# A change to a kernel

A Trainium2 kernel in raw Bass for eight cores. Each change is traced through the code before it is run; then its result is given, and at the end why.

## The inputs

From the reference program:

~~~python
kernel_name = 'mk_seq_preln_d1_jaxref_2048_523892'
def setup_inputs(seed: int = 0):
    np.random.seed(seed)
    _w = jnp.asarray
    def _L0_attn_setup():
        import jax, jax.numpy as jnp
        import numpy as np
        DIM = 2048
        N_HEAD = 16
        HEAD_DIM = DIM // N_HEAD
        key = jax.random.key(seed)
        k1, k2, k3 = jax.random.split(key, 3)
        B, N = (8, 4096)
        x = jax.random.normal(k1, (B, N, DIM), dtype=jnp.float32)
        w_qkv = jax.random.normal(k2, (3 * DIM, DIM), dtype=jnp.float32) * DIM ** (-0.5)
        w_proj = jax.random.normal(k3, (DIM, DIM), dtype=jnp.float32) * DIM ** (-0.5)
        return {'x': x, 'w_qkv': w_qkv, 'w_proj': w_proj}
    _L0_attn_in = _L0_attn_setup()
    def _L0_ffn_setup():
        import jax, jax.numpy as jnp
        import numpy as np
        LHS_BITS = 8
        RHS_BITS = 8
        def fake_quant(x, bits, axes):
            qmax = 2.0 ** (bits - 1) - 1.0
            amax = jnp.max(jnp.abs(x), axis=axes, keepdims=True)
            scale = jnp.where(amax > 0, amax / qmax, jnp.ones_like(amax))
            q = jnp.clip(jnp.round(x / scale), -qmax, qmax) * scale
            return x + jax.lax.stop_gradient(q - x)
        key = jax.random.key(seed)
        k1, k2, k3 = jax.random.split(key, 3)
        B, S, D, F = (4, 2048, 2048, 2048)
        x = jax.random.normal(k1, (B, S, D), dtype=jnp.float32)
        kernel = jax.random.normal(k2, (D, F), dtype=jnp.float32) * (1.0 / np.sqrt(D))
        bias = jax.random.normal(k3, (F,), dtype=jnp.float32) * 0.02
        return {'x': x, 'kernel': kernel, 'bias': bias}
    _L0_ffn_in = _L0_ffn_setup()
    _d = {
        "L0_attn_x": _L0_attn_in["x"],
        "L0_attn_w_qkv": _L0_attn_in["w_qkv"],
        "L0_attn_w_proj": _L0_attn_in["w_proj"],
        "L0_ffn_kernel": _L0_ffn_in["kernel"],
        "L0_ffn_bias": _L0_ffn_in["bias"],
    }
    _x0 = _d["L0_attn_x"]
    _d["L0_attn_x"] = jax.random.normal(jax.random.fold_in(jax.random.key(seed), 1), (1, 8192, 2048), dtype=_x0.dtype)
    del _x0
    return _d
~~~

## The kernel

This version passes the check below. Parts that the changes do not touch are left out, as marked.

~~~python
import numpy as np
import ml_dtypes
import concourse.bass as bass
import concourse.mybir as mybir
from concourse.bass_utils import run_bass_kernel_spmd
# ... lines 6 to 12 stand in the diff
NL, D, H, HD, E = 1024, 2048, 16, 128, 6144
NT, NC, NE, NG = 8, 16, 48, 32
SCALE = float(HD) ** -0.5
EPS = 1e-5
# ... lines 17 to 33 stand in the diff
NS = Y0 + 32
YORD = ([(k, u) for u in range(4) for k in range(2)]
        + [(k, u) for k in range(2, NT) for u in range(4)])
YIDX = {ku: y for y, ku in enumerate(YORD)}
# ... lines 38 to 102 stand in the diff
    xqT = A("xqT", [128, 16384], BF16, offset=32768)
    yI = A("yI", [128, 16384], I16, offset=32768)
    xr = A("xr", [128, 16384], F32, offset=65536)
    kq = [A(f"kq{u}", [128, 8192], BF16,
            offset=16384 if u == 0 else 131072 + 16384 * (u - 1))
# ... lines 108 to 117 stand in the diff
    C_BN2 = [48, 72]
    C_MV = [96 + 2 * t for t in range(8)]
    C_RS = [112 + t for t in range(8)]
    C_NB = [120 + t for t in range(8)]
# ... lines 122 to 126 left out
    C_NMU = [212 + t for t in range(8)]
# ... lines 128 to 130 left out
    C_RR = [244 + t for t in range(8)]
# ... lines 132 to 134 left out
    C_RY = [276 + t for t in range(8)]
# ... lines 136 to 142 stand in the diff
            sems[name] = nc.semaphore(name).__enter__()
            cnt[name] = 0
        return sems[name]
    def inc(instr, name, k=1):
        h = S_(name)
        instr.then_inc(h, k)
        cnt[name] += k
        return (name, cnt[name])
    def wt(eng, handle):
        eng.wait_ge(S_(handle[0]), handle[1])
# ... lines 153 to 167 left out
    def qkv_dst(e, h):
        T = (qT, kT, vT)[e // 16]
        return T.rearrange("p (x i t) -> p i x t", x=512, i=16, t=2)[
            :, e % 16, 256 * h:256 * h + 256, :]
# ... lines 172 to 177 left out
    def piece_dst(t, i):
        n0 = 128 * (t % 4) + 32 * i
        return aT.rearrange("p (h c n) -> p h c n", h=2, c=NC)[:, 1, :, n0:n0 + 32]
    def piece_cols(t):
# ... lines 182 to 187 stand in the diff
        else:
            eng.wait_ge(S_("qEvS"), j // 2 + 1)
    with nc.Block() as blk:
        @blk.sync
        def _(sync):
            for t in range(NT):
                inc(sync.dma_start(xbuf[t][:, :],
                                   d_xatt[128 * t:128 * (t + 1), :]),
                    f"xL{t}", 16)
# ... lines 197 to 229 stand in the diff
                    V8[b % 2].rearrange("p (c n) -> p c n", c=NC),
                    vT[:, 2048 * b:2048 * (b + 1)]), f"vT{b}", 16)
            def l_transpose(b):
                sync.wait_ge(S_("lQ"), 2 * b + 2)
# ... lines 234 to 248 stand in the diff
                    sync.wait_ge(S_("yRg"), 1)
                inc(sync.dma_start(
                    d_out[128 * k:128 * (k + 1), :].rearrange(
# ... lines 252 to 258 stand in the diff
            l_transpose(1)
            v_transpose(7)
            l_transpose(2)
            sync.wait_ge(S_("tO"), NG)
# ... lines 263 to 272 stand in the diff
            out_store(1)
# ... lines 274 to 285 left out
            sync.wait_ge(S_("oS"), 16 * (NT + 4))
# ... lines 287 to 295 stand in the diff
                                     2048 * i:2048 * (i + 1)]),
                    f"wpL{u}", 16)
# ... lines 298 to 306 left out
            def rstd4(t):
                g.wait_ge(S_("aVar"), t + 1)
                _, m2, rs, nb = piece_cols(t)
                h = inc(g.tensor_tensor(rs, m2[:, :, 1],
                                        cc(C_NHALF).broadcast_to([128, 4]),
# ... lines 312 to 346 stand in the diff
            h = inc(g.tensor_scalar(tt[k % 3][:, 1024:2048], y_int(k)[:, 1024:2048],
                                    cc(C_SY[k]), None, ALU.mult), "gS")
# ... lines 349 to 351 left out
        def _(s):
            def norm(t):
                s.wait_ge(S_("aRs"), 2 * t + 2)
                inc(s.activation(abuf[t % 4][:, :], xbuf[t][:, :], AF.Identity,
                                 bias=cc(C_NB[t]), scale=cc(C_RS[t])), "aN")
            def norm4(t):
                s.wait_ge(S_("aRs4"), 2 * (t - VT) + 2)
                s.wait_ge(S_("aT"), 2 * (t - 3))
                _, _, rs, nb = piece_cols(t)
                for i in range(4):
                    cs = slice(512 * i, 512 * (i + 1))
                    inc(s.activation(abuf[t % 4][:, cs], xbuf[t][:, cs], AF.Identity,
                                     bias=nb[:, i:i + 1], scale=rs[:, i:i + 1]), "aN4")
            def at_evac(t):
                s.wait_ge(S_("aT"), 2 * t + 2)
                src = pH[1][:, :].rearrange("p (c n) -> p c n", c=8)
                inc(s.copy(at_dst(t, 1), src), "aEvS")
# ... lines 369 to 388 stand in the diff
                    s.wait_ge(S_("vTr"), g - 1)
                for j in range(4):
                    cs = slice(128 * j, 128 * (j + 1))
# ... lines 392 to 394 left out
                inc(i, "sEx")
# ... lines 396 to 402 stand in the diff
                           neg[:, :].unsqueeze(1).broadcast_to([128, 4, 128])), "sMk")
# ... lines 404 to 412 left out
            def l_center(b, h):
                cs = slice(1024 * h, 1024 * (h + 1))
# ... lines 415 to 448 left out
            q_evac(2)
# ... lines 450 to 463 stand in the diff
                b, r = (sl - L0) // LP, (sl - L0) % LP
                if 0 <= b < NT:
# ... lines 466 to 485 left out
            s.wait_ge(S_("yS"), NT)
# ... lines 487 to 491 left out
        def _(v):
# ... lines 493 to 507 left out
            def norm(t):
                v.wait_ge(S_("aRs"), t + 5)
                v.wait_ge(S_("aT"), 2 * (t - 3))
# ... lines 511 to 547 left out
            def at_evac(t, both=False):
                v.wait_ge(S_("aT"), 2 * t + 1)
                src = pH[0][:, :].rearrange("p (c n) -> p c n", c=8)
                inc(v.tensor_copy(at_dst(t, 0), src), "aEvV")
                if both:
                    v.wait_ge(S_("aT"), 2 * t + 2)
                    src = pH[1][:, :].rearrange("p (c n) -> p c n", c=8)
                    inc(v.tensor_copy(at_dst(t, 1), src), "aEvS")
# ... lines 556 to 563 stand in the diff
                else:
                    inc(v.tensor_copy(qkv_dst(e, h), qkv_src(j)), "qEvV")
# ... lines 566 to 570 left out
            def bias_quant():
                v.wait_ge(S_("bL"), 16)
                h = inc(v.reduce_max(cc(C_KA), bia[:, :], AX.X,
                                     apply_absolute_value=True), "vS")
                wt(v, h)
                h = scale_of(cc(C_KA), cc(C_KS), cc(C_KR), "vS")
                wt(v, h)
                h = inc(v.tensor_scalar(bia[:, :], bia[:, :],
                                        cc(C_KR), MAGIC, ALU.mult, ALU.add),
                        "vS")
# ... lines 581 to 591 stand in the diff
                h = inc(v.tensor_reduce(
                    kSm[:, 0:4], kMT.rearrange("p (j n) -> p j n", j=4), AX.X,
                    ALU.max), "vS")
                wt(v, h)
                for q in range(1, 4):
                    h = inc(v.tensor_copy(kSm[0:32, 4 * q:4 * q + 4],
                                          kSm[32 * q:32 * q + 32, 0:4]), "vS")
                wt(v, h)
                h = inc(v.tensor_reduce(
                    kSm[0:32, 16:20],
                    kSm[0:32, 0:16].rearrange("p (q j) -> p j q", q=4), AX.X,
                    ALU.max), "vS")
                wt(v, h)
                h = inc(v.tensor_scalar(kSm[0:32, 20:24], kSm[0:32, 16:20], Q,
                                        GUARD, ALU.mult, ALU.max), "vS")
                wt(v, h)
                h = inc(v.reciprocal(kSm[0:32, 24:28], kSm[0:32, 20:24]), "vS")
                wt(v, h)
                for q in range(1, 4):
                    h = inc(v.tensor_copy(kSm[32 * q:32 * q + 32, 20:28],
                                          kSm[0:32, 20:28]), "vS")
                wt(v, h)
                h = inc(v.tensor_copy(
                    kE.rearrange("p (j n) -> p j n", j=8),
# ... lines 616 to 636 stand in the diff
                    cc(C_NM[g % 2], 4),
                    pF[3 + g % 2].rearrange("p (j n) -> p j n", j=4), AX.X,
                    ALU.max, negate=True), "vMx")
            def a_recip(g):
# ... lines 641 to 643 left out
                inc(v.reciprocal(cc(C_RD[g % 2], 4), cc(C_DEN[g % 2], 4)),
# ... lines 645 to 650 stand in the diff
            def p_evac(b, u):
                v.wait_ge(S_("pMM"), 4 * b + u + 1)
# ... lines 653 to 680 left out
            def l_quant(b, h):
                cs = slice(1024 * h, 1024 * (h + 1))
# ... lines 683 to 687 left out
            def y_evac(k, u):
                y = YIDX[(k, u)]
                v.wait_ge(S_("yMM"), y + 1)
# ... lines 691 to 703 stand in the diff
                scale_of(cc(C_YM[k % 2]), cc(C_SY[k]), cc(C_RY[k]), "yS")
# ... lines 705 to 734 left out
# ... lines 735 to 752 stand in the diff
# ... lines 753 to 762 left out
# ... lines 763 to 770 stand in the diff
                            h_y0 = inc(v.reduce_max(
                                cc(C_YM[k % 2] + 1), tt[k % 3][:, 0:1024], AX.X),
# ... lines 773 to 796 left out
            for h2, (f0, f1) in enumerate(LASTF):
                if h2 == 2:
# ... lines 799 to 802 left out
                    h_y4 = inc(v.tensor_scalar(cc(C_YM[k % 2]), cc(C_YM[k % 2]), Q,
                                               GUARD, ALU.mult, ALU.max), "vS")
                v.wait_ge(S_("yMM"), 4 * NT + h2)
# ... lines 806 to 812 stand in the diff
# ... lines 813 to 830 left out
        def _(tn):
            def a_transpose(t):
                tn.wait_ge(S_("aN"), t + 1)
                for hb in range(2):
# ... lines 835 to 841 left out
                    inc(tr, "aT")
            def q_part(j, c0, c1):
# ... lines 844 to 855 stand in the diff
                if c1 == NC:
# ... lines 857 to 863 stand in the diff
# ... lines 864 to 867 left out
# ... lines 868 to 885 stand in the diff
                    c0 = 512 * g + 128 * j
                    mm = tn.matmul(out, qT[:, c0:c0 + 128], kT[:, c0:c0 + 128],
                                   start=False, stop=True, skip_group_check=True)
                inc(mm, "tS")
            def av(g):
# ... lines 891 to 895 left out
                for j in range(4):
                    cs = slice(128 * j, 128 * (j + 1))
# ... lines 898 to 902 left out
            def p_part(b, u, c0, c1):
                f = P0 + 4 * b + u
                if c0 == 0:
# ... lines 906 to 909 left out
                    if f - 3 < P0:
                        wait_job_evac(tn, NQ + f - 3)
# ... lines 912 to 923 left out
            def y_part(k, u, c0, c1):
                y = YIDX[(k, u)]
                if c0 == 0:
                    if u == 0:
                        tn.wait_ge(S_(f"lT{k}"), 16)
                    if k == 0:
                        tn.wait_ge(S_(f"kqL{u}"), 16)
# ... lines 931 to 936 left out
                    if y >= 4:
                        tn.wait_ge(S_("yEv"), y - 3)
# ... lines 939 to 947 left out
            def y_last():
                k, u = NT - 1, 3
                w = kq[u].rearrange("p (f c n) -> p c f n", f=4, c=NC, n=128)
                for h, (f0, f1) in enumerate(LASTF):
                    if h == 0:
                        tn.wait_ge(S_("yEv"), 4 * NT - 4)
# ... lines 954 to 997 left out
# ... lines 998 to 1004 stand in the diff
# ... lines 1005 to 1021 left out
def _host_inputs(L0_attn_x, L0_attn_w_qkv, L0_attn_w_proj, L0_ffn_kernel,
# ... lines 1023 to 1029 left out
    Wk = np.asarray(L0_ffn_kernel, dtype=np.float32).reshape(NC, 128, NC, 128)
# ... lines 1031 to 1037 stand in the diff
    neg = m.astype(BF)
# ... lines 1039 to 1073 left out
~~~

## The check

Each version is built for the chip and then run in the instruction-level simulator with its race detector on. The run must end, and the outputs must be finite and agree with the reference within bounds. A version can fail by a data race, a semaphore race, a deadlock, NaN or inf, wrong values, a read of memory that it has not written, or a refusal by the build. The simulator fills memory that was never written with NaN and refuses most reads of bytes that still belong to an earlier tile.

## Change 1, to the kernel above

~~~diff
--- before.py
+++ after.py
@@ -6,7 +6,9 @@
 BF = ml_dtypes.bfloat16
 F32 = mybir.dt.float32
 BF16 = mybir.dt.bfloat16
+F16 = mybir.dt.float16
 I16 = mybir.dt.int16
+I8 = mybir.dt.int8
 AF = mybir.ActivationFunctionType
 ALU = mybir.AluOpType
 AX = mybir.AxisListType
@@ -17,17 +19,17 @@
 GUARD = 1e-30
 Q = 1.0 / 127.0
 MAGIC = 12582912.0
-NW = 6
-HEADE = 4
-TAILE = NW
-PREP0, PREPN = 8, 4
+NW, NX = 6, 4
+HEADE, SE0, NP = 4, 6, 18
+TAILE = NE - SE0 - 2 * NP
 VT = 6
 JOBS = ([(e, 0) for e in range(HEADE)] + [(e, 1) for e in range(HEADE)]
-        + [(e, h) for e in range(HEADE, NE - TAILE) for h in range(2)]
+        + [(e, h) for e in range(HEADE, SE0) for h in range(2)]
         + [(e, 0) for e in range(NE - TAILE, NE)]
         + [(e, 1) for e in range(NE - TAILE, NE)])
 NJ = len(JOBS)
 JIDX = {jb: j for j, jb in enumerate(JOBS)}
+NH = 2 * SE0
 NQ = NJ - TAILE
 P0 = TAILE
 Y0 = P0 + 32
@@ -38,65 +40,90 @@
 L0, LP = P0 + 5, 6
 LASTF = ((0, 2), (2, 3), (3, 4))
 LASTC = ((1536, 1792), (1792, 2048), (0, 512), (512, 1024), (1024, 1536))
-WP_WITH = {20: (0, 0), 23: (0, 1), 26: (1, 0), 29: (1, 1), 41: (0, 2), 42: (0, 3),
-           43: (1, 2), 44: (1, 3), 45: (2, 0), 46: (2, 1), 47: (2, 2)}
 SLOTB = (0, 1, 5)
 def _qbank(j):
-    if j == 10:
-        return 5
     if j >= NQ:
         return SLOTB[(j - NQ) % 3]
-    return j % 5 if j < NQ - 10 else j % 3
+    if j >= NH:
+        return (j - NH) % 3
+    return {10: 5, 11: 3}.get(j, j % 5)
 QBANK = [_qbank(j) for j in range(NJ)]
 QPREV = [max([i for i in range(j) if QBANK[i] == QBANK[j]], default=None)
          for j in range(NJ)]
+def wslot(e):
+    if e < NW:
+        return e
+    if e < NW + NX:
+        return e
+    return (e - NW - NX) % NW
+def wcount(e):
+    return 16 * (1 + sum(wslot(i) == wslot(e) for i in range(e)))
+def prod(p, m):
+    if p == 0 and m in (2, 5):
+        return 1 if m == 2 else 2
+    if m in (2, 5):
+        return 7 * p - 5 + (4 if m == 2 else 5)
+    o = {1: 1, 4: 2, 3: 3, 7: 6, 6: 7}[m]
+    if p == NP - 1 and m in (7, 6):
+        o -= 2
+    return 2 + 7 * p + o
+def panel_steps(p):
+    return (0, 1) if p < 2 else (1 + (p % 3 == 0) + (p % 6 == 1), 1)
 def build_program():
-    nc = bass.Bass("TRN2", target_bir_lowering=False)
+    nc = bass.Bass("TRN2", target_bir_lowering=False,
+                   dynamic_dma_scratch_size=8192)
     d_xatt = nc.dram_tensor("x_att", [NL, D], F32, kind="ExternalInput").ap()
     d_xres = nc.dram_tensor("x_res", [NL, D], F32, kind="ExternalInput").ap()
     d_wqkv = nc.dram_tensor("wqkv", [128 * NE, D], F32, kind="ExternalInput").ap()
     d_wp = nc.dram_tensor("wp", [512, 8192], F32, kind="ExternalInput").ap()
     d_wk = nc.dram_tensor("wk", [D, D], F32, kind="ExternalInput").ap()
     d_bias = nc.dram_tensor("bias", [1, D], F32, kind="ExternalInput").ap()
-    d_ident = nc.dram_tensor("ident", [128, 128], BF16, kind="ExternalInput").ap()
+    d_ident = nc.dram_tensor("ident", [128, 128], F16, kind="ExternalInput").ap()
     d_neg = nc.dram_tensor("neg", [128, 128], BF16, kind="ExternalInput").ap()
     d_out = nc.dram_tensor("out", [NL, D], F32, kind="ExternalOutput").ap()
-    d_kq = nc.dram_tensor("kq_spill", [512, 8192], BF16).ap()
+    d_kq = nc.dram_tensor("kq_spill", [512, 8192], I8).ap()
+    d_ks = nc.dram_tensor("ks_spill", [1, D], F32).ap()
     d_bq = nc.dram_tensor("bq_spill", [1, D], F32).ap()
-    BASE = 16640
+    BASE = 8448
     def A(name, shape, dt, offset):
         return nc.alloc_sbuf_tensor_at(name, shape, dt, offset=BASE + offset)
-    aT = A("aT", [128, 16384], BF16, offset=0)
+    aT = A("aT", [128, 16384], F16, offset=0)
     qT = A("qT", [128, 16384], BF16, offset=32768)
     kT = A("kT", [128, 16384], BF16, offset=65536)
     vT = A("vT", [128, 16384], BF16, offset=98304)
     wpq = [A(f"wpq{u}", [128, 8192], BF16,
-             offset=131072 + 16384 * u) for u in range(4)]
-    wqb = [A(f"wqb{i}", [128, 2048], BF16, offset=180224 + 4096 * i)
-           for i in range(NW)]
+             offset=131072 + 16384 * u if u < 3 else 188416) for u in range(4)]
+    wqb = [A(f"wqb{i}", [128, 2048], BF16,
+             offset=180224 + 4096 * i if i < NW else 98304 + 4096 * (i - NW))
+           for i in range(NW + NX)]
+    sA = {m: A(f"sA{m}", [128, 4096], F16, offset=o)
+          for m, o in ((1, 131072), (6, 139264), (7, 147456))}
+    wS = {m: A(f"wS{m}", [128, 1024], BF16, offset=o)
+          for m, o in ((2, 155648), (5, 157696), (6, 159744), (7, 161792),
+                       (1, 208896))}
+    part = [A(f"part{i}", [128, 512], F32, offset=216800 + 2048 * i)
+            for i in range(2)]
     Ebuf = [A(f"Ebuf{i}", [128, 512], BF16, offset=204800 + 1024 * i)
             for i in range(2)]
     aTT = [A(f"aTT{i}", [128, 512], BF16, offset=206848 + 1024 * i)
            for i in range(2)]
-    ident = A("ident", [128, 128], BF16, offset=210944)
+    ident = A("ident", [128, 128], F16, offset=210944)
     neg = A("neg", [128, 128], BF16, offset=211200)
     cols = A("cols", [128, 312], F32, offset=211456)
     xbuf = [A(f"xbuf{t}", [128, 2048], F32,
               offset=(131072 + 8192 * t) if t < 6 else (65536 + 8192 * (t - 6)))
             for t in range(NT)]
-    abuf = [A(f"abuf{i}", [128, 2048], BF16, offset=81920 + 4096 * i)
+    abuf = [A(f"abuf{i}", [128, 2048], F16, offset=81920 + 4096 * i)
             for i in range(4)]
     wkf = [A(f"wkf{i}", [128, 2048], F32, offset=163840 + 8192 * i)
            for i in range(2)]
-    kqr = [A(f"kqr{i}", [128, 2048], BF16, offset=155648 + 4096 * i)
+    kqr = [A(f"kqr{i}", [128, 2048], I8, offset=212704 + 2048 * i)
            for i in range(2)]
-    wkz = A("wkz", [128, 2048], F32, offset=139264)
     bia = A("bia", [128, 2048], F32, offset=65536)
     kM = A("kM", [128, 128], F32, offset=204800)
     kMT = A("kMT", [128, 128], F32, offset=205312)
     kE = A("kE", [128, 256], F32, offset=205824)
-    kRow = [A(f"kRow{i}", [128, 256], F32, offset=206848 + 2048 * i)
-            for i in range(2)]
+    kRow = A("kRow", [128, 256], F32, offset=206848)
     kSm = A("kSm", [128, 32], F32, offset=207872)
     hst = A("hst", [128, 256], F32, offset=204800)
     sT = qT
@@ -108,10 +135,11 @@
           for u in range(4)]
     V8 = [A(f"V8{i}", [128, 2048], BF16, offset=4096 * i) for i in range(2)]
     zb = A("zb", [128, 2048], F32, offset=8192)
-    qx = A("qx", [128, 2048], BF16, offset=196608)
+    qx = A("qx", [128, 2048], BF16, offset=180224)
     bqb = A("bqb", [128, 2048], F32, offset=0)
-    tt = [A(f"tt{i}", [128, 2048], F32,
-            offset=180224 + 8192 * i if i < 2 else 200704) for i in range(3)]
+    ksb = A("ksb", [128, 2048], F32, offset=212704)
+    tt = [A(f"tt{i}", [128, 2048], F32, offset=184320 + 8192 * i)
+          for i in range(3)]
     def cc(i, n=1):
         return cols[:, i:i + n]
     C_BN = [0, 24]
@@ -136,7 +164,7 @@
     C_EPS = 284
     C_NHALF = 285
     pF = [nc.alloc_psum_tensor(f"pF{i}", [128, 512], F32) for i in range(6)]
-    pH = [nc.alloc_psum_tensor(f"pH{i}", [128, 1024], BF16) for i in range(2)]
+    pH = [nc.alloc_psum_tensor(f"pH{i}", [128, 1024], F16) for i in range(2)]
     sems, cnt = {}, {}
     def S_(name):
         if name not in sems:
@@ -182,6 +210,19 @@
         c0 = 96 + 32 * (t - VT)
         m2 = hst[:, c0:c0 + 8].rearrange("p (i k) -> p i k", i=4)
         return c0, m2, hst[:, c0 + 8:c0 + 12], hst[:, c0 + 12:c0 + 16]
+    def pair_cols(p):
+        return SE0 + 2 * p, SE0 + 2 * p + 1
+    def pair_scale(p):
+        return SCALE if SE0 + 2 * p < 16 else 1.0
+    def bank_src(i):
+        return pF[i][:, :].rearrange("p (x t) -> p x t", x=256, t=2)
+    def part_src(p):
+        return part[p % 2].rearrange("p (x t) -> p x t", x=256, t=2)
+    def w_half(p, i, h):
+        return wqb[wslot(pair_cols(p)[i])][:, 1024 * h:1024 * (h + 1)]
+    def wait_pair_loaded(eng, p):
+        for e in pair_cols(p):
+            eng.wait_ge(S_(f"wL{wslot(e)}"), wcount(e))
     def wait_job_evac(eng, j):
         if j % 2 == 0:
             eng.wait_ge(S_("qEvV"), j // 2 + 1)
@@ -197,33 +238,38 @@
                 if t == 0:
                     inc(sync.dma_start(ident[:, :], d_ident[:, :]), "cL", 16)
             inc(sync.dma_start(neg[:, :], d_neg[:, :]), "cN", 16)
-            sync.wait_ge(S_("qMM"), 4)
+            sync.wait_ge(S_("qMM"), 8)
             inc(sync.dma_start(wkf[0][:, :], d_wk[0:128, :]), "kL0", 16)
             inc(sync.dma_start(wkf[1][:, :], d_wk[128:256, :]), "kL1", 16)
-            sync.wait_ge(S_("qMM"), 5)
             inc(sync.dma_start(bia[:, :], d_bias.partition_broadcast(128)),
                 "bL", 16)
-            sync.wait_ge(S_("bQ"), 1)
-            inc(sync.dma_start(d_bq[:, :], bia[0:1, :]), "bSt", 16)
             for ft in range(NC):
-                sync.wait_ge(S_("kZ"), ft + 1)
+                if ft == 1:
+                    sync.wait_ge(S_("bQ"), 1)
+                    inc(sync.dma_start(d_bq[:, :], bia[0:1, :]), "bSt", 16)
+                sync.wait_ge(S_("kQ"), ft + 1)
                 if ft + 2 < NC:
                     inc(sync.dma_start(
                         wkf[ft % 2][:, :],
                         d_wk[128 * (ft + 2):128 * (ft + 3), :]),
                         f"kL{ft % 2}", 16)
                 u, f4 = ft // 4, ft % 4
-                sync.wait_ge(S_("kQ"), ft + 1)
                 inc(sync.dma_start(
                     d_kq[128 * u:128 * (u + 1), 2048 * f4:2048 * (f4 + 1)],
                     kqr[ft % 2][:, :]), f"kSp{ft % 2}", 16)
+                inc(sync.dma_start(d_ks[:, 128 * ft:128 * (ft + 1)],
+                                   kRow[0:1, 0:128]), "kRs", 16)
             def v_transpose(b):
                 if b == 0:
                     sync.wait_ge(S_("qEvV"), NQ // 2)
                     sync.wait_ge(S_("qEvS"), NQ // 2)
+                    sync.wait_ge(S_("sC11"), NP)
+                    sync.wait_ge(S_("sC21"), NP)
                 elif b == 4:
                     sync.wait_ge(S_("qEvV"), NJ // 2)
                     sync.wait_ge(S_("qEvS"), NJ // 2)
+                    sync.wait_ge(S_("sC12"), NP)
+                    sync.wait_ge(S_("sC22"), NP)
                 if b >= 2:
                     sync.wait_ge(S_("tO"), 4 * b - 4)
                 inc(sync.dma_start_transpose(
@@ -234,15 +280,6 @@
                 inc(sync.dma_start_transpose(
                     xqT[:, 2048 * b:2048 * (b + 1)].rearrange(
                         "p (c n) -> p c n", c=NC), qx[:, :]), f"lT{b}", 16)
-            def kq_load(u):
-                if u == 0:
-                    sync.wait_ge(S_("kSp0"), 128)
-                    sync.wait_ge(S_("kSp1"), 128)
-                    sync.wait_ge(S_("qMM"), NJ)
-                else:
-                    sync.wait_ge(S_("pMM"), 28 + u)
-                inc(sync.dma_start(kq[u][:, :], d_kq[128 * u:128 * (u + 1), :]),
-                    f"kqL{u}", 16)
             def out_store(k):
                 sync.wait_ge(S_("yR"), k + 1)
                 if k == NT - 2:
@@ -252,7 +289,6 @@
                         "p (h c) -> p h c", h=2), xr_tile(k)), "oS", 16)
             for b in range(5):
                 v_transpose(b)
-            kq_load(0)
             l_transpose(0)
             v_transpose(5)
             v_transpose(6)
@@ -263,10 +299,10 @@
             sync.wait_ge(S_("bSt"), 16)
             inc(sync.dma_start(bqb[:, :], d_bq.partition_broadcast(128)),
                 "bqL", 16)
-            kq_load(1)
+            sync.wait_ge(S_("kRs"), 16 * NC)
+            inc(sync.dma_start(ksb[:, :], d_ks.partition_broadcast(128)),
+                "ksL", 16)
             l_transpose(3)
-            kq_load(2)
-            kq_load(3)
             l_transpose(4)
             out_store(0)
             l_transpose(5)
@@ -287,9 +323,9 @@
         @blk.gpsimd
         def _(g):
             def wq_load(e):
-                inc(g.dma_start(wqb[e % NW][:, :],
+                inc(g.dma_start(wqb[wslot(e)][:, :],
                                 d_wqkv[128 * e:128 * (e + 1), :]),
-                    f"wL{e % NW}", 16)
+                    f"wL{wslot(e)}", 16)
             def wp_load(u, i):
                 inc(g.dma_start(wpq[u][:, 2048 * i:2048 * (i + 1)],
                                 d_wp[128 * u:128 * (u + 1),
@@ -312,35 +348,88 @@
                                         ALU.pow), "aRs4")
                 wt(g, h)
                 inc(g.tensor_tensor(nb, m2[:, :, 0], rs, ALU.mult), "aRs4")
+            def w_sums(p):
+                wait_pair_loaded(g, p)
+                if p >= 1:
+                    g.wait_ge(S_("sMM"), prod(p - 1, 5))
+                inc(g.tensor_tensor(wS[2][:, :], w_half(p, 1, 0), w_half(p, 1, 1),
+                                    ALU.add), "wSg")
+                inc(g.tensor_tensor(wS[5][:, :], w_half(p, 0, 0), w_half(p, 0, 1),
+                                    ALU.add), "wSg")
+            def kq_load(u):
+                if u == 0:
+                    g.wait_ge(S_("kSp0"), 128)
+                    g.wait_ge(S_("kSp1"), 128)
+                    g.wait_ge(S_("qMM"), NJ)
+                else:
+                    g.wait_ge(S_("pMM"), 28 + u)
+                inc(g.dma_start(kq[u][:, :], d_kq[128 * u:128 * (u + 1), :],
+                                max_dma_last_dim=2048), f"kqL{u}", 16)
             g.wait_ge(S_("vNh"), 1)
             rstd(0)
-            for e in range(NE):
+            for e in range(NW):
                 if e < 5:
                     g.wait_ge(S_(f"xL{e + 1}"), 16)
-                if e >= NW:
-                    g.wait_ge(S_("qMM"), JIDX[(e - NW, 1)] + 1)
                 wq_load(e)
                 if e < 5:
                     rstd(e + 1)
                 if e == 5:
                     rstd4(6)
                     rstd4(7)
-                if e == 41:
-                    g.wait_ge(S_("kSp0"), 128)
-                    g.wait_ge(S_("kSp1"), 128)
-                if e in WP_WITH:
-                    wp_load(*WP_WITH[e])
+            for e in range(NW, NW + NX):
+                wq_load(e)
+            for e in range(2):
+                g.wait_ge(S_("qMM"), JIDX[(e, 1)] + 1)
+                wq_load(e + NW + NX)
+            w_sums(0)
+            for e in range(2, NW):
+                g.wait_ge(S_("qMM"), JIDX[(e, 1)] + 1)
+                wq_load(e + NW + NX)
+            for p in range(1, NP + 1):
+                if p < NP:
+                    w_sums(p)
+                e = NW + NX + NW + 2 * (p - 3)
+                if p >= 3 and e < NE:
+                    g.wait_ge(S_("wSg"), 2 * p)
+                    g.wait_ge(S_("wSd"), 3 * p)
+                    g.wait_ge(S_("sMM"), prod(p - 1, 3))
+                    wq_load(e)
+                    wq_load(e + 1)
+            g.wait_ge(S_("sMM"), prod(NP - 1, 1))
+            wp_load(0, 0)
+            wp_load(0, 1)
+            g.wait_ge(S_("sMM"), prod(NP - 1, 6))
+            wp_load(0, 2)
+            wp_load(0, 3)
+            for i in range(4):
+                wp_load(1, i)
+            g.wait_ge(S_("kQ"), NC - 1)
+            wp_load(2, 0)
+            wp_load(2, 1)
+            g.wait_ge(S_("kQ"), NC)
+            wp_load(2, 2)
+            wp_load(2, 3)
             def norm(n):
                 g.wait_ge(S_("vRc"), n + 1)
                 e3 = Ebuf[n % 2].rearrange("p (j n) -> p j n", j=4)
                 rb = cc(C_RD[n % 2], 4).unsqueeze(2).broadcast_to([128, 4, 128])
                 inc(g.tensor_tensor(e3, e3, rb, ALU.mult), "gNm")
-            wp_load(2, 3)
             for n in range(NG):
                 norm(n)
                 if n < 4:
                     g.wait_ge(S_("qMM"), JIDX[(NE - TAILE + n, 1)] + 1)
                     wp_load(3, n)
+                if n == 16:
+                    kq_load(0)
+            for u in range(1, 4):
+                kq_load(u)
+            g.wait_ge(S_("bqL"), 16)
+            for y in range(4 * (NT - 1)):
+                k, u = YORD[y]
+                cs = slice(512 * u, 512 * (u + 1))
+                g.wait_ge(S_("yEv"), y + 1)
+                inc(g.tensor_tensor(tt[k % 3][:, cs], tt[k % 3][:, cs], bqb[:, cs],
+                                    ALU.add), "yB")
             k = NT - 2
             g.wait_ge(S_("yZ"), k + 1)
             h1 = xr_half(k, 1)
@@ -369,20 +458,28 @@
             def q_evac(j):
                 e, h = JOBS[j]
                 s.wait_ge(S_("qMM"), j + 1)
-                if e == 16:
-                    s.wait_ge(S_("bSt"), 16)
                 if e < 16:
                     inc(s.activation(qkv_dst(e, h), qkv_src(j), AF.Copy,
                                      scale=SCALE), "qEvS" if j % 2 else "qEvV")
                 else:
                     inc(s.copy(qkv_dst(e, h), qkv_src(j)), "qEvS")
-            def k_round(ft):
-                s.wait_ge(S_("kSc"), ft + 1)
-                if ft >= 1:
-                    s.wait_ge(S_("kQ"), ft)
-                inc(s.activation(wkz.rearrange("p (c n) -> p c n", c=NC),
-                                 wkf[ft % 2].rearrange("p (n c) -> p c n", c=NC),
-                                 AF.Copy, bias=MAGIC), "kZ")
+            def c_early(p):
+                st = 3 * (p % 2)
+                e1, e2 = pair_cols(p)
+                if e1 == 16:
+                    s.wait_ge(S_("bSt"), 16)
+                s.wait_ge(S_("sMM"), prod(p, 4))
+                inc(s.activation(qkv_dst(e2, 0), bank_src(st + 1), AF.Copy,
+                                 scale=pair_scale(p)), "sC21")
+                s.wait_ge(S_("sMM"), prod(p, 3))
+                inc(s.activation(qkv_dst(e1, 1), bank_src(st + 2), AF.Copy,
+                                 scale=pair_scale(p)), "sC12")
+            def m2_copy(p):
+                s.wait_ge(S_("sMM"), prod(p, 2))
+                if p >= 2:
+                    s.wait_ge(S_("sC22"), p - 1)
+                inc(s.activation(part[p % 2][:, :], pF[3 * (p % 2) + 1][:, :],
+                                 AF.Copy, scale=pair_scale(p)), "sE2")
             def exps(g):
                 s.wait_ge(S_("vMx"), g + 1)
                 if g >= 2:
@@ -396,7 +493,9 @@
             def mask(g):
                 if g == 0:
                     s.wait_ge(S_("cN"), 16)
-                    s.wait_ge(S_("qEvV"), (NQ - 10) // 2)
+                    s.wait_ge(S_("sT"), NP)
+                if g == 1:
+                    s.wait_ge(S_("sC11"), NP)
                 if g >= 2:
                     s.wait_ge(S_("sEx"), g - 1)
                 inc(s.copy(pF[3 + g % 2].rearrange("p (j n) -> p j n", j=4),
@@ -450,14 +549,17 @@
             norm4(6)
             q_evac(3)
             norm4(7)
-            for j in range(4, NQ):
-                if j % 2 == 1:
-                    q_evac(j)
-                ft, ph = (j - PREP0) // PREPN, (j - PREP0) % PREPN
-                if ph == 3 and 0 <= ft < NC:
-                    k_round(ft)
-                if j in (NQ - 5, NQ - 3):
-                    mask((j - NQ + 5) // 2)
+            for j in range(5, NH, 2):
+                q_evac(j)
+            m2_copy(0)
+            for p in range(NP):
+                c_early(p)
+                if p + 1 < NP:
+                    m2_copy(p + 1)
+            for j in range(NH + 1, NQ, 2):
+                q_evac(j)
+                if j >= NQ - 3:
+                    mask((j - NQ + 3) // 2)
             for sl in range(NS + 2):
                 if 1 <= sl <= TAILE and (NQ + sl - 1) % 2 == 1:
                     q_evac(NQ + sl - 1)
@@ -556,8 +658,6 @@
             def q_evac(j):
                 e, h = JOBS[j]
                 v.wait_ge(S_("qMM"), j + 1)
-                if e == 16:
-                    v.wait_ge(S_("bSt"), 16)
                 if e < 16:
                     inc(v.tensor_scalar(qkv_dst(e, h), qkv_src(j), SCALE, None,
                                         ALU.mult), "qEvV")
@@ -581,11 +681,12 @@
                 wt(v, h)
                 inc(v.tensor_scalar(bia[:, :], bia[:, :], MAGIC,
                                     cc(C_KS), ALU.subtract, ALU.mult), "bQ")
-            def k_scale(ft):
+            def k_max(ft):
                 v.wait_ge(S_(f"kL{ft % 2}"), 16 * (ft // 2 + 1))
                 w3 = wkf[ft % 2].rearrange("p (n c) -> p n c", c=NC)
-                h = inc(v.reduce_max(kM[:, :], w3, AX.X,
-                                     apply_absolute_value=True), "vS")
+                return inc(v.reduce_max(kM[:, :], w3, AX.X,
+                                        apply_absolute_value=True), "vS")
+            def k_scale(ft, h):
                 wt(v, h)
                 h = inc(v.transpose(kMT[:, :], kM[:, :]), "vS")
                 wt(v, h)
@@ -616,21 +717,82 @@
                     kSm[:, 20:28].unsqueeze(2).broadcast_to([128, 8, 32])),
                     "vS")
                 wt(v, h)
-                return inc(v.transpose(kRow[ft % 2][:, :], kE[:, :]), "vS")
-            def k_mult(ft, h):
-                wt(v, h)
-                w3 = wkf[ft % 2].rearrange("p (n c) -> p n c", c=NC)
-                rb = kRow[ft % 2][:, 128:256].unsqueeze(2).broadcast_to([128, 128, NC])
-                inc(v.tensor_tensor(w3, w3, rb, ALU.mult), "kSc")
-            def k_quant(ft):
-                v.wait_ge(S_("kZ"), ft + 1)
+                if ft >= 1:
+                    v.wait_ge(S_("kRs"), 16 * ft)
+                return inc(v.transpose(kRow[:, :], kE[:, :]), "vS")
+            def k_quant(ft, h):
+                wt(v, h)
                 if ft >= 2:
                     v.wait_ge(S_(f"kSp{ft % 2}"), 16 * (ft // 2))
+                w3 = wkf[ft % 2].rearrange("p (n c) -> p n c", c=NC)
+                rb = kRow[:, 128:256].unsqueeze(2).broadcast_to([128, 128, NC])
+                inc(v.tensor_tensor(kqr[ft % 2].rearrange("p (c n) -> p n c", c=NC),
+                                    w3, rb, ALU.mult), "kQ")
+            def k_step(i, h):
+                ft = i // 3
+                if i % 3 == 0:
+                    return k_max(ft)
+                if i % 3 == 1:
+                    return k_scale(ft, h)
+                k_quant(ft, h)
+            def x_sum(m):
+                a11, a21, a12, a22 = (aT[:, 4096 * i:4096 * (i + 1)]
+                                      for i in range(4))
+                if m == 4:
+                    v.wait_ge(S_("qMM"), NH)
+                    v.wait_ge(S_("vSx"), 3)
+                out, i0, i1, op = {
+                    1: (sA[1][:, :], a11, a22, ALU.add),
+                    6: (sA[6][:, :], a11, a12, ALU.add),
+                    7: (sA[7][:, :], a21, a22, ALU.add),
+                    4: (a21, a21, a11, ALU.subtract),
+                    3: (a12, a12, a22, ALU.subtract)}[m]
+                inc(v.tensor_tensor(out, i0, i1, op), "vSx")
+            def x_back(h):
+                a11, a21, a12, a22 = (aT[:, 4096 * i:4096 * (i + 1)]
+                                      for i in range(4))
+                v.wait_ge(S_("sMM"), prod(NP - 1, 3 if h else 4))
+                if h:
+                    inc(v.tensor_tensor(a12, a12, a22, ALU.add), "vXb")
+                else:
+                    inc(v.tensor_tensor(a21, a21, a11, ALU.add), "vXb")
+            def w_diffs(p):
+                wait_pair_loaded(v, p)
+                if p >= 1:
+                    v.wait_ge(S_("sMM"), prod(p - 1, 6))
+                inc(v.tensor_tensor(wS[1][:, :], w_half(p, 0, 0), w_half(p, 1, 1),
+                                    ALU.add), "wSd")
+                inc(v.tensor_tensor(wS[6][:, :], w_half(p, 1, 0), w_half(p, 0, 0),
+                                    ALU.subtract), "wSd")
+                inc(v.tensor_tensor(wS[7][:, :], w_half(p, 0, 1), w_half(p, 1, 1),
+                                    ALU.subtract), "wSd")
+            def m5_add(p):
+                v.wait_ge(S_("sMM"), prod(p, 5))
+                v.wait_ge(S_("sE2"), p + 1)
                 inc(v.scalar_tensor_tensor(
-                    kqr[ft % 2].rearrange("p (c n) -> p c n", c=NC),
-                    wkz.rearrange("p (c n) -> p c n", c=NC), MAGIC,
-                    kRow[ft % 2][:, 0:128].unsqueeze(1).broadcast_to([128, NC, 128]),
-                    ALU.subtract, ALU.mult), "kQ")
+                    part[p % 2][:, :], pF[3 * (p % 2) + 2][:, :], pair_scale(p),
+                    part[p % 2][:, :], ALU.mult, ALU.add), "sWp")
+            def m1_sub(p):
+                v.wait_ge(S_("sMM"), prod(p, 1))
+                v.wait_ge(S_("sWp"), p + 1)
+                inc(v.scalar_tensor_tensor(
+                    part[p % 2][:, :], pF[3 * (p % 2)][:, :], pair_scale(p),
+                    part[p % 2][:, :], ALU.mult, ALU.subtract), "sT")
+            def c_late(p, i):
+                e1, e2 = pair_cols(p)
+                if i == 0:
+                    if e1 == 16:
+                        v.wait_ge(S_("bSt"), 16)
+                    v.wait_ge(S_("sMM"), prod(p, 7))
+                    v.wait_ge(S_("sT"), p + 1)
+                    inc(v.scalar_tensor_tensor(
+                        qkv_dst(e1, 0), bank_src(3 * (p % 2) + 1), pair_scale(p),
+                        part_src(p), ALU.mult, ALU.add), "sC11")
+                else:
+                    v.wait_ge(S_("sMM"), prod(p, 6))
+                    inc(v.scalar_tensor_tensor(
+                        qkv_dst(e2, 1), bank_src(3 * (p % 2) + 2), pair_scale(p),
+                        part_src(p), ALU.mult, ALU.add), "sC22")
             def row_max(g):
                 v.wait_ge(S_("tS"), g + 1)
                 inc(v.tensor_reduce(
@@ -645,6 +807,8 @@
                     "vRc")
             def a_transp(g):
                 v.wait_ge(S_("gNm"), g + 1)
+                if g == 0:
+                    v.wait_ge(S_("kRs"), 16 * NC)
                 if g >= 2:
                     v.wait_ge(S_("tO"), g - 1)
                 inc(v.transpose(aTT[g % 2][:, :], Ebuf[g % 2][:, :]), "vTr")
@@ -691,13 +855,17 @@
                 if u == 0:
                     v.wait_ge(S_("lSx"), k + 1)
                 if k == 0 and u == 0:
-                    v.wait_ge(S_("bqL"), 16)
+                    v.wait_ge(S_("ksL"), 16)
                 cs = slice(512 * u, 512 * (u + 1))
                 return inc(v.scalar_tensor_tensor(
                     tt[k % 3][:, cs], pF[y % 4][:, :], cc(C_SX[k]),
-                    bqb[:, cs], ALU.mult, ALU.add), "yEv")
-            def y_scale(k, h):
-                wt(v, h)
+                    ksb[:, cs], ALU.mult, ALU.mult), "yEv")
+            def y_bias(h, cs):
+                wt(v, h)
+                t7 = tt[(NT - 1) % 3][:, cs]
+                return inc(v.tensor_tensor(t7, t7, bqb[:, cs], ALU.add), "vS")
+            def y_scale(k):
+                v.wait_ge(S_("yB"), YIDX[(k, 3)] + 1)
                 h = inc(v.reduce_max(cc(C_YM[k % 2]), tt[k % 3][:, :], AX.X),
                         "vS")
                 wt(v, h)
@@ -735,18 +903,40 @@
             x_transp(6)
             x_transp(7)
             v.wait_ge(S_("qEvV"), 2)
-            for j in range(4, NQ):
+            for j in range(4, NH, 2):
+                q_evac(j)
+                if j >= 6:
+                    x_sum({6: 1, 8: 6, 10: 7}[j])
+            x_sum(4)
+            w_diffs(0)
+            x_sum(3)
+            m5_add(0)
+            k, h = 0, None
+            for p in range(NP):
+                if p:
+                    w_diffs(p)
+                m1_sub(p)
+                for _ in range(panel_steps(p)[0]):
+                    h = k_step(k, h)
+                    k += 1
+                if p + 1 < NP:
+                    m5_add(p + 1)
+                else:
+                    x_back(0)
+                    x_back(1)
+                c_late(p, 0)
+                for _ in range(panel_steps(p)[1]):
+                    h = k_step(k, h)
+                    k += 1
+                c_late(p, 1)
+                if p == 2:
+                    bias_quant()
+            for j in range(NH, NQ):
                 if j % 2 == 0:
                     q_evac(j)
-                ft, ph = (j - PREP0) // PREPN, (j - PREP0) % PREPN
-                if ph == 0 and 0 <= ft < NC:
-                    h_ks = k_scale(ft)
-                if ph == 1 and 1 <= ft <= NC:
-                    k_quant(ft - 1)
-                if ph == 2 and 0 <= ft < NC:
-                    k_mult(ft, h_ks)
-                if j == PREP0 + 1:
-                    bias_quant()
+                while k < 3 * NC and (k - 3 * NC + 6) <= 2 * (j - NH):
+                    h = k_step(k, h)
+                    k += 1
             for sl in range(NS + 1):
                 if sl < NG:
                     row_max(sl)
@@ -763,8 +953,10 @@
                 if Y0 <= f < NS - 1:
                     k, u = YORD[f - Y0]
                     h_ev = y_evac(k, u)
-                    if u == 3 and k < NT - 1:
-                        y_scale(k, h_ev)
+                    if f > Y0 and YORD[f - Y0 - 1][1] == 3:
+                        y_scale(YORD[f - Y0 - 1][0])
+                    if k == NT - 1:
+                        h_ev = y_bias(h_ev, slice(512 * u, 512 * (u + 1)))
                     if k == NT - 1 and u >= 1:
                         if u == 1:
                             wt(v, h_ev)
@@ -806,7 +998,8 @@
                 cs = slice(1536 + 128 * f0, 1536 + 128 * f1)
                 h_ev = inc(v.scalar_tensor_tensor(
                     tt[k % 3][:, cs], pF[3 + h2][:, 0:128 * (f1 - f0)], cc(C_SX[k]),
-                    bqb[:, cs], ALU.mult, ALU.add), "yEv")
+                    ksb[:, cs], ALU.mult, ALU.mult), "yEv")
+                h_ev = y_bias(h_ev, cs)
                 wt(v, h_ev)
                 h_y2 = inc(v.reduce_max(cc(C_YM[k % 2] + 3 + h2),
                                         tt[k % 3][:, cs], AX.X), "vS")
@@ -844,12 +1037,22 @@
                 e, h = JOBS[j]
                 if c0 == 0:
                     if h == 0:
-                        tn.wait_ge(S_(f"wL{e % NW}"), 16 * (e // NW + 1))
+                        tn.wait_ge(S_(f"wL{wslot(e)}"), wcount(e))
                     if QPREV[j] is not None:
                         wait_job_evac(tn, QPREV[j])
+                    if j == NH:
+                        tn.wait_ge(S_("sT"), NP - 1)
+                    elif j == NH + 1:
+                        tn.wait_ge(S_("sC11"), NP - 1)
+                    elif j == NH + 2:
+                        tn.wait_ge(S_("sC22"), NP - 1)
+                    elif j == NQ + 2:
+                        tn.wait_ge(S_("sC22"), NP)
                 for c in range(c0, c1):
+                    if c == NC // 2 and j in (NH, NQ):
+                        tn.wait_ge(S_("vXb"), 1 if j == NH else 2)
                     mm = tn.matmul(pF[QBANK[j]][:, :],
-                                   wqb[e % NW][:, 128 * c:128 * (c + 1)],
+                                   wqb[wslot(e)][:, 128 * c:128 * (c + 1)],
                                    aT[:, 8192 * h + 512 * c:
                                       8192 * h + 512 * (c + 1)],
                                    start=(c == 0), stop=(c == NC - 1))
@@ -857,7 +1060,7 @@
                     inc(mm, "qMM")
             def q_tiles(j, t0, t1, a=0, b=NC):
                 e, h = JOBS[j]
-                tn.wait_ge(S_(f"wL{e % NW}"), 16)
+                tn.wait_ge(S_(f"wL{wslot(e)}"), 16)
                 if t0 == 0 and QPREV[j] is not None:
                     wait_job_evac(tn, QPREV[j])
                 if 4 * h + t1 <= VT:
@@ -868,18 +1071,73 @@
                 for c in range(a, b):
                     c0 = 8192 * h + 512 * c
                     mm = tn.matmul(pF[QBANK[j]][:, 128 * t0:128 * t1],
-                                   wqb[e % NW][:, 128 * c:128 * (c + 1)],
+                                   wqb[wslot(e)][:, 128 * c:128 * (c + 1)],
                                    aT[:, c0 + 128 * t0:c0 + 128 * t1],
                                    start=(c == 0), stop=(c == NC - 1))
                 if t1 == 4 and b == NC:
                     inc(mm, "qMM")
+            def product(p, m):
+                st = 3 * (p % 2)
+                a11, x4, x3, a22 = (aT[:, 4096 * i:4096 * (i + 1)]
+                                    for i in range(4))
+                w, x, bank = {
+                    2: (wS[2][:, :], a11, st + 1), 5: (wS[5][:, :], a22, st + 2),
+                    1: (wS[1][:, :], sA[1][:, :], st),
+                    4: (w_half(p, 1, 1), x4, st + 1),
+                    3: (w_half(p, 0, 0), x3, st + 2),
+                    7: (wS[7][:, :], sA[7][:, :], st + 1),
+                    6: (wS[6][:, :], sA[6][:, :], st + 2)}[m]
+                if m == 2:
+                    tn.wait_ge(S_("wSg"), 2 * p + 1)
+                    if p >= 2:
+                        tn.wait_ge(S_("sC11"), p - 1)
+                    else:
+                        wait_job_evac(tn, (6, 9)[p])
+                elif m == 5:
+                    tn.wait_ge(S_("wSg"), 2 * p + 2)
+                    if p >= 2:
+                        tn.wait_ge(S_("sC22"), p - 1)
+                    else:
+                        wait_job_evac(tn, (7, 10)[p])
+                elif m == 1:
+                    tn.wait_ge(S_("wSd"), 3 * p + 1)
+                    if p >= 2:
+                        tn.wait_ge(S_("sT"), p - 1)
+                    else:
+                        wait_job_evac(tn, (5, 11)[p])
+                        tn.wait_ge(S_("vSx"), 1)
+                elif m == 4:
+                    wait_pair_loaded(tn, p)
+                    tn.wait_ge(S_("sE2"), p + 1)
+                    if p == 0:
+                        tn.wait_ge(S_("vSx"), 4)
+                elif m == 3:
+                    tn.wait_ge(S_("sWp"), p + 1)
+                    if p == 0:
+                        tn.wait_ge(S_("vSx"), 5)
+                elif m == 7:
+                    tn.wait_ge(S_("wSd"), 3 * p + 3)
+                    tn.wait_ge(S_("sC21"), p + 1)
+                else:
+                    tn.wait_ge(S_("sC12"), p + 1)
+                first = m in (2, 5, 1)
+                for c in range(NC // 2):
+                    mm = tn.matmul(pF[bank][:, :], w[:, 128 * c:128 * (c + 1)],
+                                   x[:, 512 * c:512 * (c + 1)],
+                                   start=first and c == 0, stop=c == NC // 2 - 1,
+                                   skip_group_check=not first)
+                inc(mm, "sMM")
             def scores(g):
                 if g == 0:
                     tn.wait_ge(S_("qEvV"), NQ // 2)
                     tn.wait_ge(S_("qEvS"), NQ // 2)
+                    tn.wait_ge(S_("sC11"), NP)
+                    tn.wait_ge(S_("sC21"), NP)
                 if g == 16:
                     tn.wait_ge(S_("qEvV"), NJ // 2)
                     tn.wait_ge(S_("qEvS"), NJ // 2)
+                    tn.wait_ge(S_("sC12"), NP)
+                    tn.wait_ge(S_("sC22"), NP)
                 tn.wait_ge(S_("sMk"), g + 1)
                 for j in range(4):
                     out = pF[3 + g % 2][:, 128 * j:128 * (j + 1)]
@@ -998,7 +1256,19 @@
             q_part(8, 14, NC)
             q_part(9, 0, NC)
             q_part(10, 14, NC)
-            for j in range(11, NQ):
+            q_part(11, 0, NC)
+            product(0, 2)
+            product(0, 5)
+            for p in range(NP):
+                product(p, 1)
+                product(p, 4)
+                product(p, 3)
+                if p + 1 < NP:
+                    product(p + 1, 2)
+                    product(p + 1, 5)
+                product(p, 7)
+                product(p, 6)
+            for j in range(NH, NQ):
                 q_part(j, 0, NC)
             for sl in range(NS):
                 if 1 <= sl < NG:
@@ -1031,7 +1301,7 @@
     Wk = np.ascontiguousarray(Wk.transpose(2, 1, 3, 0)).reshape(D, D)
     biasr = np.ascontiguousarray(
         np.asarray(L0_ffn_bias, dtype=np.float32).reshape(1, D))
-    ident = np.eye(128, dtype=np.float32).astype(BF)
+    ident = np.eye(128, dtype=np.float16)
     m = np.full((128, 128), -1e30, dtype=np.float32)
     tok = 2 * (np.arange(128) // 32) + np.arange(128) % 2
     m[tok[:, None] == tok[None, :]] = 0.0
~~~

### Trace

1. The diff, in order.
 - Constants: F16/I8 types, `NX`, `SE0=6`, `NP=18`, so `TAILE=48-6-36=6`, `NJ=24`, `NQ=18`, `NH=12`; new bank map, `wslot`, `wcount`, `prod`, `panel_steps`.
 - Allocation: `BASE` 8448, scratch 8192; aT/abuf/ident/pH to F16; new sA, wS, part, ksb; kqr to I8; wpq3, qx, tt moved; wkz removed.
 - sync: `kRs`, `ksL`, new waits; kq loads move to gpsimd.
 - gpsimd: `w_sums`, new load order, `yB` bias loop.
 - ACT: `c_early`, `m2_copy`, changed masks; `k_round` removed.
 - DVE: `x_sum`, `w_diffs`, `m5_add`, `m1_sub`, `c_late`, `x_back`, new k steps, deferred `y_scale`.
 - PE: `product`, new waits in `q_part` and `scores`.
 - Host: ident in F16.

2. Space. `part1` ends at 216800+4096=220896; plus 8448 is 229344, below 229376 (224 KiB). The scratch shrinks by 8192 and so does `BASE`. cols ends at 211456+1248=212704, where kqr begins; kqr ends at 216800, where part begins. wS1 fills 208896..210944, up to ident. It fits.

3. Is the algebra right? Columns 8192h+512c make a11=(h0,c<8), a21=(h0,c≥8), a12=(h1,c<8), a22=(h1,c≥8). With w_half(i,h) as W, M1=(W11+W22)(X11+X22), M2=(W21+W22)X11, M3=W11(X12-X22), M4=W22(X21-X11), M5=(W11+W12)X22, M6=(W21-W11)(X11+X12), M7=(W12-W22)(X21+X22). Bank st+1 holds M2, then +M4 (copied as C21), then +M7. Bank st+2 holds M5, +M3 (C12), +M6. part becomes M1-(M2+M5). C11 = M2+M4+M7+part and C22 = M5+M3+M6+part reduce to Strassen's forms. Signs agree.

4. `prod` counts. PE order: p0 gives m2=1, m5=2, m1=3, m4=4, m3=5, then p1's 2,5 = 6,7, then p0's 7,6 = 8,9; `prod(1,2)=7-5+4=6`, `prod(0,6)=9`, `prod(1,1)=10`. Last pair: 122,123,124,125,126, equal to 7·18. All agree.

5. PSUM reuse. p=0 uses banks 0,1,2, whose last early jobs are 5,6,7, as waited. p=1 uses 3,4,5: jobs 11,9,10, as waited. Later: m1 waits `sT>=p-1`, m2 `sC11>=p-1`, m5 `sC22>=p-1`, each covering pair p-2. M4 waits `sE2`, M3 `sWp`, M7 `sC21`, M6 `sC12`, so no accumulation meets a reader in its bank. Accumulating matmuls use start=False on bits set by M2/M5, which the Trainium skill's PSUM page says then adds. Jobs 12,13,14 wait for pair 16's readers (17 counts); job 20, in bank 5, waits `sC22` 18. `mask(0)` waits `sT` 18, `mask(1)` `sC11` 18. Ordered.

6. Does the tail read aT before restoration? Job 12 (h=0) reaches a21 at c=8 and waits `vXb` 1. Job 18 (h=1) reads a12 at c=0..7, yet its `vXb` 2 wait stands at c==8, too late. Another route: job 15 sits in bank 0 after job 12, so it waits for `q_evac(12)` on `qEvV`; DVE issues that after `x_back(1)`, and the Trainium skill states the Vector queue is strict FIFO. PE runs 15 before 18. The misplaced wait is harmless.

7. In-place sums. `x_sum(4)` waits `qMM` 12 (the twelve early plain jobs done) and `vSx` 3 (sums read). M4 waits `vSx` 4, M3 5. `x_back` waits prod(17,4), then prod(17,3), the last readers. `x_sum(1)` after job 6's evacuation has all eight tiles behind it, and sA/wS lie in xbuf0..3, consumed by then.

8. Weight slots. e=6..9 sit in vT bytes; vT is first written by e=32 (p=13). e=16,17 reuse slots 0,1 of e=10,11 (p=2): at p=3 the load waits wSg 6, wSd 9, prod(2,3). At p=18, e=46,47 replace e=40,41 after the same waits with 36, 54, 124. e=42..45 take slots 2..5, and `wp_load(3,n)` at 188416+4096n waits for exactly e=42+n. wpq0 over sA1/sA6 waits prod 122/126; wpq1 over sA7/wS waits 126; wpq2 over wkf0/wkf1 waits kQ 15/16.

9. Does anything cycle in the pair loop? DVE iteration p: w_diffs needs prod(p-1,6); PE needs wSg from gpsimd plus `sC12` from ACT, and before that m2/m5 of p needing only c_late(p-2). ACT `m2_copy(p+1)` follows `c_early(p)` and needs c_late(p-1,1), already issued. `m5_add(p+1)` then precedes c_late(p), and PE issues m5 of p+1 before m7 of p. No circle.

10. Weight quantisation. Steps: 2 in p0,p1; 32+5+2 in p2..17, total 41; jobs 12..15 take 2,2,2,1 for 48. `kRow` is rewritten after `kRs` 16·ft, and kSp waits guard kqr. Sync at ft=1 waits bQ, from p=2 on DVE, after k_step 2 gave kQ 1, and k_scale(1) needs only ft=0's DMA. kT writes (p=5) wait `bSt`. kq is cast I8 to BF16 by a gpsimd DMA, which the Trainium skill permits for SWDGE only.

11. ksb covers kqr and part; sync waits `kRs` but not kSp's last counts. gpsimd waits kSp 128 in `kq_load(0)` at n=16, then norm(17..31) feeds a_transp, av and `tO` 32, which sync waits. Part's readers are covered by PE's sC waits. Kept in order. aTT0 over kRow waits `kRs` 256 in `a_transp`.

12. Output end. gpsimd adds bqb after bqL and yEv y+1, for y<28 (k≤6); `y_scale(k)` waits YIDX+1, and is called at y=7,8,12,...,28. ACT and sync wait for scales one slot later, but the next y job needs only the lT transposes and earlier `yEv` counts: lT2 belongs to slots 27 and 28 while y=8 is slot 46. For k=7 `y_bias` runs on DVE with its own `yEv` wait. qx (180224..184320) lies below tt (184320..208896); tt is first written after all P jobs. Lines such as 705-734 are left out, so nothing rests on them.

13. Operands: F16 transposes write F16 PSUM, as the PSUM page requires of transposes; DVE takes one PSUM input each time; gpsimd touches SBUF alone. Mixed bf16 weights and fp16 moving data are not ruled out there.

14. The riskiest new access is the restored a12 read by job 18, closed by job 15's wait on `qEvV`. Next come ksb over kqr and the builder's view of mixed dtypes. No fault was found; a pass is expected.

Verdict before the run: it passes the check (chance of passing: 79 in 100).

### Result

The version passed the check.

## Why change 1 passed

A near version failed with a data race:

~~~text
RaceCondition: Single-core race (core 0)
WRITE(aTT0_73) without proper synchronization with prior op READ(kRow_98) that updates kRs to 256, but this WRITE only waited on kRs >= 240. The prior op is SDMA packets on HWDGE queue of SP (qSPDynamicHW) engines 0 (#59 on engine 0).
Prior Instruction I-197 :  SP DMACopy out=[dt.float32@ks_spill_set+1920:[[128, 1], [1, 128]]] in=[dt.float32@kRow_98_set:[[256, 1], [1, 128]]] queue=qSPDynamicHW mode=Copy oob_is_err=True cce_op=AluOpType.bypass single_packet=False ant_dge_precooked=True  update:S[kRs]+=16
[cut]
~~~

From that version to this one (the hunks that bear on the fault; 7 others are left out):

~~~diff
--- before.py
+++ after.py
@@ -810,4 +808,6 @@
             def a_transp(g):
                 v.wait_ge(S_("gNm"), g + 1)
+                if g == 0:
+                    v.wait_ge(S_("kRs"), 16 * NC)
                 if g >= 2:
                     v.wait_ge(S_("tO"), g - 1)
~~~

The place most easily broken is `kRow`, which changes lifetime. The change adds a DMA that reads it, `inc(sync.dma_start(d_ks[:, 128 * ft:128 * (ft + 1)], kRow[0:1, 0:128]), "kRs", 16)`, and `kRow` shares its bytes with `aTT0` (both offset 206848).

In `k_scale` the wait `if ft >= 1: v.wait_ge(S_("kRs"), 16 * ft)` holds each rewrite until the previous row has been stored, so Vector's last such wait is 16·15 = 240. Nothing in `k_scale` waits for the sixteenth store. The next writer is `a_transp(0)`, whose `v.transpose(aTT[g % 2][:, :], Ebuf[g % 2][:, :])` fills those bytes.

The near version lacks the wait there, and its message says so: WRITE(aTT0_73) against READ(kRow_98), "only waited on kRs >= 240" where the read raises it to 256. Its DMA writes `ks_spill_set+1920` = 128·15, the last panel's row. In this version `if g == 0: v.wait_ge(S_("kRs"), 16 * NC)` waits for 256. The rule, from the message and the DMA page, is that of the counts on its semaphore only the full completion count shows the DMA has finished with its bytes; an intermediate value does not. The seven other hunks of that diff are not printed; the two sides of the race that the message names are `aTT0` and `kRow`.

The trace in hindsight. The forecast was right. Step 11 carried the deciding line: "aTT0 over kRow waits `kRs` 256 in `a_transp`", though step 14 ranked the a12 read by job 18 as riskiest. Step 10's count "2 in p0,p1; 32+5+2 in p2..17, total 41" is right: `panel_steps` gives 1 each for p0 and p1, and over p2..17 16 late steps, 16 base early ones, 5 for p=3,6,9,12,15 and 2 for p=7,13, so 2+39 = 41. Step 7 is loose at "sA/wS lie in xbuf0..3": `wS[1]` stands at 208896, outside every xbuf, as step 2 has it; the verdict does not turn on this. Step 12 says some lines are left out and rests nothing on them. The pass settles in the simulator the doubts on mixed operand types and the late `vXb` wait; a chip run was not run.

To carry over. When a change adds a DMA that reads a buffer whose bytes another name reuses, check that the first writer under the other name waits for the last DMA's full count, since an in-loop wait for the previous round stops one short.
